# A change to a kernel

A Trainium2 kernel in raw Bass. Each change is traced through the code before it is run; then its result is given, and at the end why.

## The inputs

From the reference program:

~~~python
kernel_name = 'mk_gnn_ffn_d4_gnn_r64_41c606'
~~~

The reference program's inputs, by name, type and shape:

~~~text
x: float32 [128, 512]
src: int32 [2048]
dst: int32 [2048]
edge_weight: float32 [2048]
L0_gnn_emb_1: float32 [512, 128]
L0_gnn_emb_2: float32 [512, 128]
L0_gnn_alpha_p: float32 [1]
L0_gnn_beta_p: float32 [1]
L0_ffn_Wg: float32 [512, 8]
L0_ffn_W1: float32 [8, 512, 1024]
L0_ffn_b1: float32 [8, 1024]
L0_ffn_W2: float32 [8, 1024, 512]
L0_ffn_b2: float32 [8, 512]
L1_gnn_eps: float32 []
L1_gnn_W1: float32 [512, 512]
L1_gnn_b1: float32 [512]
L1_gnn_W2: float32 [512, 512]
L1_gnn_b2: float32 [512]
L1_gnn_gamma: float32 [512]
L1_gnn_beta: float32 [512]
L1_ffn_Wr: float32 [512, 8]
L1_ffn_br: float32 [8]
L1_ffn_W1: float32 [8, 512, 32]
L1_ffn_b1: float32 [8, 32]
L1_ffn_W2: float32 [8, 32, 512]
L1_ffn_b2: float32 [8, 512]
L2_gnn_gate_W: float32 [512, 4]
L2_gnn_gate_b: float32 [4]
L2_gnn_Wl: float32 [4, 2, 512, 512]
L2_gnn_bl: float32 [4, 2, 512]
L2_gnn_Wr: float32 [4, 2, 512, 512]
L2_ffn_rw: float32 [7, 512]
L2_ffn_rb: float32 [7]
L2_ffn_w1: float32 [8, 512, 2048]
L2_ffn_b1: float32 [8, 2048]
L2_ffn_w2: float32 [8, 2048, 512]
L2_ffn_b2: float32 [8, 512]
L3_gnn_Wq: float32 [512, 512]
L3_gnn_Wk: float32 [512, 512]
L3_gnn_Wv: float32 [512, 512]
L3_gnn_Wo: float32 [512, 512]
L3_gnn_ln1_g: float32 [512]
L3_gnn_ln1_b: float32 [512]
L3_gnn_ln2_g: float32 [512]
L3_gnn_ln2_b: float32 [512]
L3_gnn_W1: float32 [512, 32]
L3_gnn_b1: float32 [32]
L3_gnn_W2: float32 [32, 512]
L3_gnn_b2: float32 [512]
L3_ffn_gate_w: float32 [8, 512]
L3_ffn_w1: float32 [8, 1024, 512]
L3_ffn_w2: float32 [8, 512, 1024]
L3_ffn_sg_gate: float32 [1024, 512]
L3_ffn_sg_up: float32 [1024, 512]
L3_ffn_sg_down: float32 [512, 1024]
~~~

## The kernel

This version passes the check below. Parts that the changes do not touch are left out, as marked.

~~~python
from contextlib import ExitStack
import concourse.bass as bass
from concourse import mybir
P = 128
D = 512
KC = D // P
NE = 2048
EC = NE // P
# ... lines 9 to 19 stand in the diff
HEADS = 8
DK = D // HEADS
H1 = 32
LN_EPS = 1e-5
MASKED = -1e30
# ... lines 25 to 29 left out
AX_X = mybir.AxisListType.X
G_L0F = 0
G_L1G = G_L0F + 32
G_L2G = G_L1G + 2
G_L2F = G_L2G + 16
G_L3G = G_L2F + 64
# ... lines 36 to 48 stand in the diff
        if s < 2:
            return self.g0 + s
# ... lines 51 to 58 stand in the diff
    return 16 * (g // RAW_SLOTS + 1)
NORMED = ["l0g", "l0f", "l1g", "l1g_out", "l1f", "l2g", "l2f", "l3g", "l3g_mid", "l3g_out", "l3f"]
# ... lines 61 to 73 left out
def nth(stage, tag):
    return STAGES[stage].index(tag) + 1
# ... lines 76 to 81 left out
def gnn_ffn_kernel(nc, A, out):
    with ExitStack() as ctx:
        def sb(name, shape, dt=F32):
            return ctx.enter_context(nc.sbuf_tensor(name, shape, dt))
# ... lines 86 to 88 left out
        def sm(name):
            if name not in named:
                named[name] = ctx.enter_context(nc.semaphore("s_" + name))
            return named[name]
        raw = sb("raw", [P, RAW_SLOTS, KC, D])
        w_hi = sb("w_hi", [P, SPLIT_SLOTS, KC, D], F32R)
        w_lo = sb("w_lo", [P, SPLIT_SLOTS, KC, D], F32R)
        X = sb("X", [P, D])
        XN = sb("XN", [P, D])
        XT = sb("XT", [P, KC, P])
        x_hi = sb("x_hi", [P, KC, P], F32R)
        x_lo = sb("x_lo", [P, KC, P], F32R)
        h = sb("h", [P, 2, D])
        hT_hi = sb("hT_hi", [P, 2, KC, P], F32R)
        hT_lo = sb("hT_lo", [P, 2, KC, P], F32R)
# ... lines 104 to 107 left out
        scratch = sb("scratch", [P, 4 * D])
# ... lines 109 to 113 left out
        sel_all = sb("sel_all", [P, E8, P], F32R)
        iota_t = sb("iota_t", [P, P])
        ident = sb("ident", [P, P])
        c_sd = sb("c_sd", [P, P])
# ... lines 118 to 124 stand in the diff
        ends_i = sb("ends_i", [P, 3, EC], I32)
        ends = sb("ends", [P, 2, EC])
# ... lines 127 to 135 left out
        scal = sb("scal", [P, 3])
        ab = sb("ab", [P, 2])
        gates = sb("gates", [P, 16])
        gT = sb("gT", [E8, P])
        row = sb("row", [P, 8, E8])
        st = sb("st", [P, 6])
        mv = sb("mv", [P, 2])
# ... lines 143 to 148 stand in the diff
        edge_weight = ends_i[:, 2].bitcast(F32)
        weight_hot = affine[:].rearrange("p c n -> p (c n)").rearrange("p (k n) -> p k n", n=P)
# ... lines 151 to 157 stand in the diff
        weighted = side[:].rearrange("p c n -> p (c n)")
        values = scratch[:, 2 * D:2 * D + HEADS * (DK + 1)].rearrange("p (h d) -> p h d", d=DK + 1)
        pre = [bank("pre0"), bank("pre1")]
        tp = bank("tp")
        y = [bank("y0"), bank("y1")]
# ... lines 163 to 168 stand in the diff
        chunk_done = sm("chunk_done")
# ... lines 170 to 174 left out
        widened = sm("widened")
        bias_seeded = sm("bias_seeded")
        dve_link = sm("dve_link")
        def wait_rounded(engine, g, quarters=4, it=None):
            engine.wait_ge(w_hi_ready, at(4 * g + quarters, 32, it))
        def wait_split(engine, g, quarters=4, it=None):
# ... lines 181 to 248 left out
        def _(pool):
            n = [0]
            def link(ins):
                n[0] += 1
                ins.then_inc(sm("pool_link"), 1)
                pool.wait_ge(sm("pool_link"), n[0])
            link(pool.memset(ident[:], 0.0))
# ... lines 256 to 267 stand in the diff
            link(pool.memset(tri[:], 1.0))
            link(pool.affine_select(out=tri[:], in_=tri[:], compare_op=ALU.is_gt, fill=0.0, base=0,
                                    pattern=[[1, E8], [-1, E8]], channel_multiplier=0))
# ... lines 271 to 273 left out
            link(pool.affine_select(out=half[:, 0:1], in_=half[:, 0:1], compare_op=ALU.is_gt, fill=0.0, base=-7,
                                    pattern=[[0, 1]], channel_multiplier=1))
            pool.affine_select(out=half[:, 1:2], in_=half[:, 1:2], compare_op=ALU.is_gt, fill=-1.0, base=8,
                               pattern=[[0, 1]], channel_multiplier=-1).then_inc(sm("half"), 1)
            def widen(pipe, s):
                e, part = divmod(s, pipe.U if pipe.U == 4 else 2)
                bias_row = l0_bias_row(e) if pipe is L0F else l2_bias_row(e)
                n = pipe.widened + s - WIDE_SLOTS
                if n > 0:
                    pool.wait_ge(widened, n)
# ... lines 284 to 300 stand in the diff
                        pool.wait_ge(sm("l0_bias_in"), 16 * (E8 - WIDE_SLOTS // 2))
                    else:
                        pool.wait_ge(sm("l2_bias_in"), 16 * (E8 - WIDE_SLOTS // 4))
                    pool.wait_ge(sm("rstd"), nth("rstd", tag))
# ... lines 305 to 309 left out
        def _(act):
# ... lines 311 to 314 left out
            def round_chunk(g, it=None):
                if g >= CHUNKS:
                    return
                if g >= SPLIT_SLOTS or it is not None:
                    act.wait_ge(chunk_done, at(g - SPLIT_SLOTS + 1, 8, it))
                act.wait_ge(landed[g % RAW_SLOTS], at(arrived(g), 16, it))
                act.activation(w_hi[:, g % SPLIT_SLOTS], raw[:, g % RAW_SLOTS], ACT.Copy).then_inc(w_hi_ready, 4)
            def round_half(g, first):
                if first == 0:
                    act.wait_ge(chunk_done, g - SPLIT_SLOTS + 1)
                    act.wait_ge(landed[g % RAW_SLOTS], arrived(g))
                part = slice(first, first + 2)
                act.activation(w_hi[:, g % SPLIT_SLOTS, part], raw[:, g % RAW_SLOTS, part], ACT.Copy).then_inc(
                    w_hi_ready, 2)
# ... lines 329 to 331 left out
            def plain_x(tag, ready):
                for part in range(2):
                    act.wait_ge(sm(ready), half_of(ready, tag, part))
                    copy_turned(part, XT).then_inc(sm("xt32"), 1)
            def round_x(tag, plain):
                for part in range(2):
                    act.wait_ge(sm("xt"), half_of("xt", tag, part))
                    copy_turned(part, x_hi).then_inc(sm("xhi"), 1)
                if plain:
                    plain_x(tag, "xlo")
            def round_turned(ready, bank_ap, dst, done):
                act.wait_ge(sm(ready), 1)
                act.activation(dst, bank_ap[:].rearrange("p (c n) -> p c n", n=P), ACT.Copy).then_inc(sm(done), 1)
            def round_halves(ready, dst, done):
                for part in range(2):
                    act.wait_ge(sm(ready), part + 1)
                    copy_turned(part, dst).then_inc(sm(done), 1)
# ... lines 349 to 355 stand in the diff
                            round_chunk(g + AHEAD, it)
                        g += 1
                    if pipe.lead and s == 1:
                        round_chunk(g + AHEAD)
                    if 1 <= s <= pipe.n:
                        high_turned(s, it)
                    if s < pipe.n:
                        activate(s, it)
                    if s >= 2:
# ... lines 365 to 371 stand in the diff
                    act.activation(h[:, s % 2], pre[s % 2][:], pipe.act).then_inc(
                        sm("gate_ready") if s < pipe.lead else h_ready, 1)
                def high_turned(s, it=None):
                    act.wait_ge(h_turned, at(pipe.turned + s, 4, it))
                    act.activation(hT_hi[:, (s - 1) % 2], tp[:].rearrange("p (c n) -> p c n", n=P),
                                   ACT.Copy).then_inc(hT_hi_ready, 1)
                for s in range(4):
                    step(s)
                loops = pipe.loops() - (1 if pipe.biased is not None else 0)
                with act.Fori(0, loops) as it:
                    for s in range(4, 8):
                        step(s, it)
                for s in range(4 + 4 * loops, pipe.n + 2):
                    step(s)
# ... lines 386 to 389 left out
            def seed_bias(pipe, s, it=None):
# ... lines 391 to 394 left out
                else:
                    act.wait_ge(widened, at(pipe.widened + s - WIDE_SLOTS + 1, 4, it))
                act.activation(pre[s % 2][:], bias_wide[:, s % WIDE_SLOTS], ACT.Copy).then_inc(bias_seeded, 1)
            def weigh_hots(ks):
                for k in ks:
# ... lines 400 to 428 stand in the diff
            act.wait_ge(sm("bias_zero"), 1)
            act.wait_ge(sm("half"), 1)
            act.wait_ge(sm("bl_in"), 32)
            act.activation(bias_hl[0:16, :], l2g_raw, ACT.Copy).then_inc(sm("bias_hi"), 1)
            act.activation(l2g_raw, l2g_raw, ACT.Copy, scale=half[:, 0:1]).then_inc(sm("bias_hi"), 1)
# ... lines 434 to 438 left out
            for cols in COL_HALVES:
                act.activation(h[:, 0, cols], pre[0][:, cols], ACT.Relu).then_inc(sm("l1g_h"), 1)
            round_halves("l1g_hT", hT_hi[:, 0], "l1g_hThi")
            round_chunk(G_L1G + 2)
            round_chunk(G_L1G + 3)
# ... lines 444 to 449 stand in the diff
                small(l2_bias_row(e), A["L2_ffn_b1"][e:e + 1, :], "l2_bias_in")
            small(b2[0:E8, :], A["L2_ffn_b2"], "b2_l2")
            round_x("l2g", True)
# ... lines 453 to 458 left out
            for s in range(E4 + 2):
# ... lines 460 to 473 left out
                if s >= 2:
# ... lines 475 to 480 left out
                    act.activation(weighted[:, (s % 2) * D:(s % 2 + 1) * D], y[s % 2][:], ACT.Relu,
                                   scale=gates[:, s - 2:s - 1]).then_inc(sm("l2g_out"), 1)
# ... lines 483 to 485 left out
            def leaf_sigmoid():
                act.wait_ge(sm("l2f_tree"), 1)
                act.activation(row[:, 1, 0:7], row[:, 0, 0:7], ACT.Sigmoid).then_inc(sm("l2f_p"), 1)
# ... lines 489 to 495 stand in the diff
                small(affine[:, i], A[name].partition_broadcast(P), "affine_l3")
            small(b2[0:32, :], A["L3_gnn_W2"], "l3_small_in")
            small(b2[32:33, :], A["L3_gnn_b2"].rearrange("(a n) -> a n", a=1), "l3_small_in")
            round_chunk(G_L3G + 2)
# ... lines 500 to 508 stand in the diff
                act.wait_ge(sm("l3g_centred"), p + 1)
                act.activation(scratch[:, p * D:p * D + D], scratch[:, p * D:p * D + D], ACT.Exp).then_inc(
# ... lines 511 to 513 left out
            act.wait_ge(chunk_done, G_L3G + 3)
            act.wait_ge(sm("l3g_scores"), 1)
            act.activation(values[:, :, 0:DK], y[0][:].rearrange("p (h d) -> p h d", d=DK), ACT.Copy).then_inc(
# ... lines 517 to 537 stand in the diff
                wait_rounded(pe, g, 4, it)
                for i, (xs, ws, k) in enumerate(passes):
                    if high is not None and i in (0, KC // 2):
                        pe.wait_ge(high[0], high[1] + i // (KC // 2))
                    if i == KC:
# ... lines 543 to 548 stand in the diff
            def turn(dst, src, done, n=KC):
                for c in range(n):
                    last = pe.transpose(dst[:, c * P:(c + 1) * P], src[:, c * P:(c + 1) * P], ident[:])
                last.then_inc(done, 1)
            def turn_half(src, part, done):
                for c in range(2):
                    col = (2 * part + c) * P
                    last = pe.transpose(turned[part][:, c * P:(c + 1) * P], src[:, col:col + P], ident[:])
                last.then_inc(done, 1)
            def keep_clock(n):
                for _ in range(n):
                    pe.transpose(wt[1][:, 0:P], ident[:], ident[:])
# ... lines 561 to 577 left out
            def pipeline(pipe, router, seeded, between=None):
                def step(s, it=None):
# ... lines 580 to 582 left out
                    if s == 0:
                        high = (sm("xhi"), half_of("xhi", pipe.tag, 0))
                        low = (sm("xlo"), half_of("xlo", pipe.tag, 1))
                    if s < pipe.lead:
                        product(g, pre[s % 2][:], x_hi, x_lo, True, True, low=low, high=high)
                        if s == 0:
                            router()
                        product(g + 1, y[s % 2][:], x_hi, x_lo, True, True)
                    elif s < pipe.n:
# ... lines 592 to 600 stand in the diff
                    if 1 <= s <= pipe.n:
                        if s - 1 < pipe.lead:
# ... lines 603 to 626 left out
            def weighted_edges(ks):
                for k in ks:
                    pe.wait_ge(sm("src_ready"), k + 1)
                    pe.wait_ge(sm("weight_ready"), k + 1)
                    pe.matmul(y[0][:, 0:P], src_hot[:, k], weight_hot[:, k], start=k == 0,
                              stop=k == EC - 1).then_inc(sm("weighed"), 1)
            def counted_edges(ks):
                for k in ks:
# ... lines 635 to 643 stand in the diff
                for c in range(KC):
# ... lines 645 to 658 stand in the diff
            pe.wait_ge(sm("l0g_aTs"), 1)
            pe.matmul(tp[:, 0:P], mat_a[:], mat_b[:], start=True, stop=True).then_inc(sm("l0g_a2"), 1)
# ... lines 661 to 665 left out
            pe.matmul(wt[1][:, 0:P], agg2[:], mat_1[:], start=False, stop=True).then_inc(sm("l0g_m3"), 1)
            pe.matmul(y[0][:, 0:P], diag[:], mat_b[:], start=True, stop=False)
# ... lines 668 to 679 stand in the diff
                    pe.transpose(ms[:, 0:P], c_sd[:], ident[:]).then_inc(sm("c_dsT"), 1)
            turn_x("l0f")
# ... lines 682 to 732 left out
            for s in range(E4 + 2):
# ... lines 734 to 754 left out
                if s >= 2:
# ... lines 756 to 763 left out
                    product(g + 1, y[s % 2][:], aggT_hi[:, agg_slot(s - 2)], aggT_lo[:, agg_slot(s - 2)], False, True,
                            low=(sm("l2g_agg_lo"), s - 1))
# ... lines 766 to 769 left out
            turn_x("l3g")
            product(G_L3G, pre[0][:], x_hi, x_lo, True, True, low=(sm("xlo"), half_of("xlo", "l3g", 1)),
                    high=(sm("xhi"), half_of("xhi", "l3g", 0)))
# ... lines 773 to 790 stand in the diff
                    i = 4 * p + j
                    last = pe.transpose((tp, y[1])[p][:, j * P:(j + 1) * P], scratch[:, i * P:(i + 1) * P], ident[:])
                last.then_inc(sm("l3g_pT"), 1)
# ... lines 794 to 805 left out
            pe.wait_ge(sm("l3g_ones"), 1)
# ... lines 807 to 817 stand in the diff
                turn_half(h[:, 1], part, sm("l3g_midT"))
            pe.wait_ge(sm("l3_small_in"), 64)
            for c in range(KC):
                if c % 2 == 0:
                    pe.wait_ge(sm("l3g_midTs"), c // 2 + 1)
                last = pe.matmul(ms[0:32, 0:P], l3w1[:, c], XT[:, c], start=c == 0, stop=c == KC - 1)
# ... lines 824 to 833 left out
        def _(dve):
            n = [0]
            def link(ins):
                n[0] += 1
                ins.then_inc(dve_link, 1)
                dve.wait_ge(dve_link, n[0])
            def chunks4(ap):
                return ap[:].rearrange("p (c n) -> p c n", n=P)
# ... lines 842 to 847 stand in the diff
                                                op1=ALU.mult)
            def times_rstd_plus(dst, src, add):
                return dve.scalar_tensor_tensor(out=dst, in0=src, scalar=rstd[:, 1:2], in1=add, op0=ALU.mult,
# ... lines 851 to 867 left out
            def low_halves(ready, hi, lo, done):
                for part in range(2):
                    dve.wait_ge(sm(ready), part + 1)
                    low_half(part, hi, lo).then_inc(sm(done), 1)
# ... lines 872 to 881 stand in the diff
                i = g % SPLIT_SLOTS
                wait_rounded(dve, g, 4, it)
                dve.tensor_tensor(w_lo[:, i], raw[:, g % RAW_SLOTS], w_hi[:, i].bitcast(F32),
                                  ALU.subtract).then_inc(w_lo_ready, 4)
            def split_part(g, first, n):
                wait_rounded(dve, g, first + n)
                part = slice(first, first + n)
                dve.tensor_tensor(w_lo[:, g % SPLIT_SLOTS, part], raw[:, g % RAW_SLOTS, part],
                                  w_hi[:, g % SPLIT_SLOTS, part].bitcast(F32), ALU.subtract).then_inc(w_lo_ready, n)
# ... lines 891 to 901 left out
            def logits_in(tag, E, bias=None):
                dve.wait_ge(sm("logits"), nth("logits", tag))
                if bias is None:
                    link(dve.tensor_copy(row[:, 0, 0:E], ms[:, 0:E]))
                else:
                    return dve.tensor_tensor(row[:, 0, 0:E], ms[:, 0:E], rbias[:, bias, 0:E], ALU.add)
            def negative_max(tag, E):
                link(dve.reduce_max(row[:, 7, 2:3], row[:, 0, 0:E], AX_X))
                dve.tensor_scalar(row[:, 7, 0:1], row[:, 7, 2:3], -1.0, None, ALU.mult).then_inc(sm("max"), 1)
            def softmax_top(tag, E, k):
                dve.wait_ge(sm("exp"), nth("exp", tag))
                link(dve.reciprocal(row[:, 7, 3:4], row[:, 7, 1:2]))
                link(dve.tensor_scalar(row[:, 2, 0:E], row[:, 1, 0:E], row[:, 7, 3:4], None, ALU.mult))
                top(row[:, 2, 0:E], E, k, row[:, 2, 0:E], gates[:, 0:E]).then_inc(sm("gates"), 1)
# ... lines 916 to 922 stand in the diff
                        router()
# ... lines 924 to 929 left out
                    if 1 <= s <= pipe.n:
                        dve.wait_ge(hT_hi_ready, at(pipe.turned + s, 4, it))
                        dve.tensor_tensor(hT_lo[:, (s - 1) % 2], chunks4(tp), hT_hi[:, (s - 1) % 2].bitcast(F32),
                                          ALU.subtract).then_inc(hT_lo_ready, 1)
                    if s < pipe.lead:
                        dve.wait_ge(sm("gate_ready"), s + 1)
                        dve.wait_ge(chunk_done, pipe.chunk(s) + 2)
# ... lines 937 to 942 stand in the diff
                        split_chunk(g + AHEAD, it)
                    if s == 3 and seeded:
                        dve.wait_ge(sm("seed"), nth("seed", pipe.tag))
                        dve.tensor_tensor(X[:], X[:], wt[0][:], ALU.add).then_inc(y_summed, 1)
# ... lines 947 to 1002 left out
            dve.tensor_copy(mat_b[:], ms[:, 0:P]).then_inc(sm("l0g_aTs"), 1)
            dve.wait_ge(sm("l0g_diag"), 1)
            dve.tensor_tensor(mat_1[:], mat_a[:], diag[:], ALU.add).then_inc(sm("l0g_m1"), 1)
            dve.wait_ge(sm("l0g_a2"), 1)
# ... lines 1007 to 1023 stand in the diff
                    link(dve.tensor_scalar(row[:, 3, 3:4], scal[:, 2:3], 1.0, None, ALU.add))
                    dve.wait_ge(sm("c_dsT"), 1)
# ... lines 1026 to 1036 stand in the diff
            split_chunk(G_L1G)
            low_x("l1g")
# ... lines 1039 to 1050 left out
            dve.wait_ge(chunk_done, G_L1G + 2)
            statistics("l1g_out", pre[1][:])
            link(centre_scale("l1g_out", XN[:], pre[1][:], affine[:, 0]))
# ... lines 1054 to 1060 stand in the diff
            dve.wait_ge(sm("gates"), nth("gates", "l1f"))
            dve.wait_ge(sm("l1f_pre"), 1)
            dve.scalar_tensor_tensor(out=h[:, 0, 0:256].rearrange("p (e n) -> p e n", n=H1),
                                     in0=pre[0][:, 0:256].rearrange("p (e n) -> p e n", n=H1), scalar=0.0,
# ... lines 1065 to 1081 stand in the diff
                dve.wait_ge(sm("l2g_agg_hi"), s)
                dve.tensor_tensor(aggT_lo[:, agg_slot(s - 1)], chunks4(wt[0]), aggT_hi[:, agg_slot(s - 1)].bitcast(F32),
                                  ALU.subtract).then_inc(sm("l2g_agg_lo"), 1)
            g = G_L2G
            for s in range(E4 + 2):
# ... lines 1087 to 1100 left out
                if s >= 2:
# ... lines 1102 to 1107 left out
                    dve.tensor_tensor(X[:], X[:], weighted[:, (s % 2) * D:(s % 2 + 1) * D], ALU.add).then_inc(
                        sm("l2g_summed"), 1)
                    g += 2
                if 1 <= s <= E4 and s != 3:
# ... lines 1112 to 1121 stand in the diff
                link(dve.tensor_copy(row[:, 3, 0:1], q[:, 0:1]))
                link(dve.tensor_copy(row[:, 3, 1:2], p[:, 0:1]))
                for width, (a, b) in ((2, (3, 4)), (4, (4, None))):
# ... lines 1125 to 1128 left out
                    last = dve.tensor_tensor(nxt[:, :, 1], leaf, p[:, width - 1:2 * width - 1], ALU.mult)
                    if b is None:
# ... lines 1131 to 1154 stand in the diff
                dve.wait_ge(sm("l3g_pT"), p + 1)
                dve.tensor_tensor(side[:, 2 * p:2 * p + 2].rearrange("p c n -> p (c n)").rearrange(
                    "p (c n) -> p c n", n=P), chunks4((tp, y[1])[p]), c_sd[:].unsqueeze(1).broadcast_to([P, 4, P]),
                    ALU.mult).then_inc(sm("l3g_pTs"), 1)
            for p in range(2):
                hs = slice(4 * p, 4 * p + 4)
                dve.wait_ge(sm("l3g_av"), p + 1)
# ... lines 1162 to 1173 stand in the diff
            dve.wait_ge(sm("affine_l3"), 64)
            link(centre_scale("l3g_mid", h[:, 1], h[:, 1], affine[:, 0]))
            dve.wait_ge(sm("rstd"), nth("rstd", "l3g_mid"))
# ... lines 1177 to 1196 stand in the diff
                negative_max("l3f", E8)
                dve.wait_ge(sm("exp"), nth("exp", "l3f"))
# ... lines 1199 to 1209 left out
def _in_order(ups, downs, lead=0):
# ... lines 1211 to 1263 left out
~~~

## The check

Each version is built for the chip and then run in the instruction-level simulator with its race detector on. The run must end, and the outputs must be finite and agree with the reference within bounds. A version can fail by a data race, a semaphore race, a deadlock, NaN or inf, wrong values, a read of memory that it has not written, or a refusal by the build. The simulator fills memory that was never written with NaN and refuses most reads of bytes that still belong to an earlier tile.

## Change 1, to the kernel above

~~~diff
--- before.py
+++ after.py
@@ -9,11 +9,11 @@
 RAW_SLOTS = 8
 SPLIT_SLOTS = 4
 WIDE_SLOTS = 4
-BRIDGE = {"l0g": 0, "l0f": 0, "l1g": 20, "l1f": 37, "l2g": 23, "l2f": 30, "l3g": 28, "l3f": 14}
+BRIDGE = {"l0g": 14, "l0f": 0, "l1g": 20, "l1f": 37, "l2g": 23, "l2f": 30, "l3g": 28, "l3f": 14}
 BRIDGE_L3G_OUT = (15, 33)
 HOT_GROUP = 4
-HOTS_AHEAD = 2
-COUNTS_AHEAD = 5
+HOTS_AHEAD = 10
+COUNTS_AHEAD = 12
 AHEAD = 2
 E8 = 8
 E4 = 4
@@ -36,13 +36,13 @@
 G_L3F = G_L3G + 4
 CHUNKS = G_L3F + 38
 class Pipe:
-    def __init__(self, tag, g0, n, per_expert, turned, summed, act, lead=0, biased=None, widened=None, rounded=0):
+    def __init__(self, tag, g0, n, per_expert, turned, summed, act, lead=0, biased=None, widened=None, rounded=0, routed=1):
         self.tag, self.g0, self.n, self.U = tag, g0, n, per_expert
         self.turned = turned
         self.summed = summed
         self.act, self.lead = act, lead
         self.biased, self.widened = biased, widened
-        self.rounded = rounded
+        self.rounded, self.routed = rounded, routed
     def chunk(self, s):
         if self.lead:
             return self.g0 + 2 * s if s <= self.n else self.g0 + 2 * self.n + (s - self.n)
@@ -51,8 +51,8 @@
         return self.g0 + 2 * (s - 1) if s <= self.n else self.g0 + 2 * self.n - 1
     def loops(self):
         return (self.n - 4) // 4
-L0F = Pipe("l0f", G_L0F, 16, 2, 0, 1, ACT.Gelu_apprx_tanh, biased=0, widened=0, rounded=1)
-L2F = Pipe("l2f", G_L2F, 32, 4, 16, 1 + 8 + 1, ACT.Gelu, biased=16, widened=16 - WIDE_SLOTS)
+L0F = Pipe("l0f", G_L0F, 16, 2, 0, 1, ACT.Gelu_apprx_tanh, biased=0, widened=0, rounded=2, routed=0)
+L2F = Pipe("l2f", G_L2F, 32, 4, 16, 1 + 8 + 1, ACT.Gelu, biased=16, widened=16 - WIDE_SLOTS, rounded=2, routed=0)
 L3F = Pipe("l3f", G_L3F, 18, 2, 16 + 32, 1 + 8 + 1 + 16, ACT.Silu, lead=2)
 COL_HALVES = [slice(0, D // 2), slice(D // 2, D)]
 def arrived(g):
@@ -118,7 +118,8 @@
         c_ds = sb("c_ds", [P, P])
         agg1 = sb("agg1", [P, P])
         agg2 = sb("agg2", [P, P])
-        pen = sb("pen", [P, P])
+        pen = sb("pen", [P, P], F32R)
+        ident_r = sb("ident_r", [P, P], F32R)
         mat_a = sb("mat_a", [P, P])
         mat_b = sb("mat_b", [P, P])
         tri = sb("tri", [P, E8, E8])
@@ -143,6 +144,8 @@
         rstd = sb("rstd", [P, 2])
         mhalf = sb("mhalf", [P, 1])
         half = sb("half", [16, 2])
+        warm = sb("warm", [P, 1])
+        sel_cols = sb("sel_cols", [P, E8])
         opener = sb("opener", [1, D], mybir.dt.bfloat16)
         src_hot = raw[:, RAW_SLOTS - 2].rearrange("p c n -> p (c n)").rearrange("p (k n) -> p k n", n=P)
         dst_hot = raw[:, RAW_SLOTS - 1].rearrange("p c n -> p (c n)").rearrange("p (k n) -> p k n", n=P)
@@ -151,7 +154,7 @@
         diag = agg1
         mat_1 = c_ds
         mat_3 = mat_a
-        mat_5T = pen
+        mat_5T = mat_b
         l2g_raw = scratch[0:16, 0:D]
         late_rows = affine[:].rearrange("p c n -> p (c n)")
         cmp = mat_b[:].rearrange("p (a n) -> p a n", a=2)
@@ -163,6 +166,8 @@
         wt = [bank("wt0"), bank("wt1")]
         ms = bank("ms")
         turned = [tp, wt[0]]
+        k_turned = [y[1], ms]
+        scored = [pre[0], wt[0]]
         landed = [sm(f"landed{i}") for i in range(RAW_SLOTS)]
         w_hi_ready = sm("w_hi_ready")
         w_lo_ready = sm("w_lo_ready")
@@ -256,12 +261,11 @@
             link(pool.affine_select(out=ident[:], in_=ident[:], compare_op=ALU.not_equal, fill=1.0, base=0,
                                     pattern=[[-1, P]], channel_multiplier=1))
             link(pool.memset(mhalf[:], -0.5))
-            link(pool.memset(opener[:], 0.0))
             pool.iota(iota_t[:], pattern=[[1, P]], base=0, channel_multiplier=0,
                       allow_small_or_imprecise_dtypes=True).then_inc(sm("consts"), 1)
+            pool.memset(opener[:], 0.0).then_inc(sm("opener"), 1)
             def inv_std(tag):
-                pool.wait_ge(sm("var"), nth("var", tag))
-                link(pool.tensor_scalar(rstd[:, 0:1], mv[:, 1:2], LN_EPS, None, ALU.add))
+                pool.wait_ge(sm("var_eps"), nth("var", tag))
                 pool.tensor_tensor(rstd[:, 1:2], rstd[:, 0:1], mhalf[:], ALU.pow).then_inc(sm("rstd"), 1)
             inv_std("l0g")
             pool.wait_ge(sm("src_ready"), EC)
@@ -284,17 +288,8 @@
                 pool.wait_ge(bias_seeded, pipe.biased + s - WIDE_SLOTS + 1)
                 pool.partition_broadcast(bias_wide[:, s % WIDE_SLOTS], bias_row[:, part * D:(part + 1) * D],
                                          channels=P).then_inc(widened, 1)
-            def selectors():
-                flat = sel_all[:].rearrange("p e n -> p (e n)")
-                link(pool.memset(flat.bitcast(F32), 0.0))
-                link(pool.affine_select(out=flat, in_=flat.bitcast(F32), compare_op=ALU.not_equal, fill=1.0, base=0,
-                                        pattern=[[-1, E8], [0, P]], channel_multiplier=1))
-                pool.affine_select(out=flat, in_=flat.bitcast(F32), compare_op=ALU.not_equal, fill=1.0, base=-E8,
-                                   pattern=[[-1, E8], [0, P]], channel_multiplier=1).then_inc(sm("sel_all"), 1)
             for tag in NORMED[1:]:
                 inv_std(tag)
-                if tag == "l1g":
-                    selectors()
                 pipe = {"l0f": L0F, "l2f": L2F}.get(tag)
                 if pipe is not None:
                     if pipe is L0F:
@@ -349,7 +344,7 @@
             def pipeline(pipe, after0):
                 def step(s, it=None):
                     g = pipe.chunk(s)
-                    if pipe.lead and s == 0:
+                    if s == 0 and (pipe.lead or pipe.routed == 0):
                         after0()
                     if s < pipe.n:
                         if not (pipe.lead and s == 0) and s >= pipe.rounded:
@@ -365,7 +360,7 @@
                         round_chunk(g + AHEAD, it)
                     if pipe.biased is not None and s + 2 < pipe.n:
                         seed_bias(pipe, s + 2, it)
-                    if s == 1 and not pipe.lead:
+                    if s == 1 and pipe.routed == 1 and not pipe.lead:
                         after0()
                 def activate(s, it=None):
                     act.wait_ge(chunk_done, at(pipe.chunk(s) + 1, 8, it))
@@ -400,29 +395,35 @@
                     act.wait_ge(sm("dst_ready"), k + 1)
                     act.activation(weight_hot[:, k], dst_hot[:, k], ACT.Copy, scale=edge_weight[:, k:k + 1]).then_inc(
                         sm("weight_ready"), 1)
+            act.wait_ge(sm("consts"), 1)
+            act.activation(warm[:], mhalf[:], ACT.Exp)
+            act.wait_ge(sm("scal_in"), 16)
+            act.activation(ab[:], scal[:, 0:2], ACT.Exp).then_inc(sm("ab"), 1)
             act.wait_ge(sm("edges_in"), 16)
             weigh_hots(range(4))
             plain_x("l0g", "xt")
-            weigh_hots(range(4, 10))
-            act.wait_ge(sm("scal_in"), 16)
-            act.activation(ab[:], scal[:, 0:2], ACT.Exp).then_inc(sm("ab"), 1)
+            weigh_hots(range(4, 8))
             for i, scale in enumerate((-1.0, 1.0)):
                 act.wait_ge(sm("l0g_x12"), i + 1)
                 act.activation(h[:, 0, i * P:(i + 1) * P], pre[i][:, 0:P], ACT.Copy, scale=scale).then_inc(
                     sm("l0g_x12s"), 1)
+                if i == 0:
+                    weigh_hots(range(8, 10))
             weigh_hots(range(10, EC))
             act.wait_ge(sm("min"), 1)
             act.activation(mat_b[:], mat_a[:], ACT.Exp, scale=-1.0, bias=row[:, 0, 0:1],
                            accum_out=row[:, 0, 1:2]).then_inc(sm("exp"), 1)
             round_chunk(0)
             round_chunk(1)
-            round_chunk(2)
             act.wait_ge(sm("pre_opened"), 2)
             seed_bias(L0F, 0)
             seed_bias(L0F, 1)
             act.wait_ge(sm("counted"), EC)
             act.activation(c_sd[:], y[1][:, 0:P], ACT.Copy).then_inc(sm("c_sd"), 1)
-            round_x("l0f", True)
+            round_chunk(2)
+            round_x("l0f", False)
+            plain_x("l0f", "xt")
+            round_chunk(3)
             pipeline(L0F, lambda: exp_logits("l0f", E8))
             act.wait_ge(bias_seeded, L0F.n)
             wide_loads(act, "L2_ffn_b1")
@@ -444,6 +445,13 @@
             plain_x("l1f", "xt")
             act.wait_ge(sm("l1f_hT"), 1)
             act.activation(h[:, 1, 0:2 * P], tp[:, 0:2 * P], ACT.Copy).then_inc(sm("l1f_hTs"), 1)
+            act.activation(iota_t[:], c_ds[:], ACT.Relu, scale=-1.0, bias=1.0).then_inc(sm("unlinked"), 1)
+            act.wait_ge(sm("sel_cols"), 1)
+            act.activation(sel_all[:], sel_cols[:].unsqueeze(2).broadcast_to([P, E8, P]), ACT.Copy).then_inc(
+                sm("sel_all"), 1)
+            act.wait_ge(sm("unlinked"), 1)
+            act.activation(pen[:], iota_t[:], ACT.Copy, scale=MASKED)
+            act.activation(ident_r[:], ident[:], ACT.Copy).then_inc(sm("ident_r"), 1)
             small_done = sm("l1f_done")
             act.wait_ge(small_done, 1)
             for e in range(4, E8):
@@ -489,7 +497,10 @@
             act.wait_ge(sm("l2g_h"), E4)
             seed_bias(L2F, 0)
             seed_bias(L2F, 1)
-            round_x("l2f", True)
+            round_chunk(G_L2F + AHEAD)
+            round_x("l2f", False)
+            round_chunk(G_L2F + 1 + AHEAD)
+            plain_x("l2f", "xlo")
             pipeline(L2F, leaf_sigmoid)
             act.wait_ge(widened, L2F.widened + L2F.n - WIDE_SLOTS)
             for i, name in enumerate(("L3_gnn_ln1_g", "L3_gnn_ln1_b", "L3_gnn_ln2_g", "L3_gnn_ln2_b")):
@@ -500,9 +511,10 @@
             round_chunk(G_L3G + 3)
             round_x("l3g", False)
             act.wait_ge(chunk_done, G_L3G + 1)
-            act.activation(h[:, 0], pre[0][:], ACT.Copy).then_inc(sm("l3g_q"), 1)
+            act.activation(h[:, 0], pre[0][:], ACT.Copy, scale=DK ** -0.5).then_inc(sm("l3g_q"), 1)
             act.wait_ge(chunk_done, G_L3G + 2)
-            act.activation(h[:, 1], pre[1][:], ACT.Copy).then_inc(sm("l3g_k"), 1)
+            for cols in COL_HALVES:
+                act.activation(h[:, 1, cols], pre[1][:, cols], ACT.Copy).then_inc(sm("l3g_k"), 1)
             act.wait_ge(sm("l3g_qT"), 1)
             act.activation(scratch[:, 2 * D:3 * D], tp[:], ACT.Copy).then_inc(sm("l3g_qTs"), 1)
             def exp_half(p):
@@ -517,21 +529,21 @@
                 sm("l3g_v"), 1)
             exp_half(1)
             round_half(G_L3F, 2)
-            round_turned("l3g_aT", tp, hT_hi[:, 0], "l3g_aThi")
+            round_halves("l3g_aT", hT_hi[:, 0], "l3g_aThi")
             round_half(G_L3F + 1, 0)
+            round_half(G_L3F + 1, 2)
+            round_half(G_L3F + 2, 0)
+            round_half(G_L3F + 2, 2)
             round_halves("l3g_midT", XT, "l3g_midTs")
-            round_half(G_L3F + 1, 2)
             act.wait_ge(sm("l3g_f1"), 1)
             act.activation(fT[0:32, :], ms[0:32, 0:P], ACT.Relu, bias=l3b1[:, 0:1]).then_inc(sm("l3g_f1s"), 1)
-            round_half(G_L3F + 2, 0)
-            round_half(G_L3F + 2, 2)
             round_half(G_L3F + 3, 0)
             round_half(G_L3F + 3, 2)
             round_x("l3f", True)
             pipeline(L3F, lambda: exp_logits("l3f", E8))
         @block.tensor
         def _(pe):
-            def product(g, dst, xs_hi, xs_lo, start, stop, it=None, seeded=False, low=None, high=None):
+            def product(g, dst, xs_hi, xs_lo, start, stop, it=None, seeded=False, low=None, high=None, between=None):
                 hi, lo = w_hi[:, g % SPLIT_SLOTS], w_lo[:, g % SPLIT_SLOTS]
                 passes = [(xs_hi, hi, k) for k in range(KC)] + [(xs_hi, lo, k) for k in range(KC)] + [
                     (xs_lo, hi, k) for k in range(KC)]
@@ -543,6 +555,8 @@
                         wait_split(pe, g, 4, it)
                     if i == 2 * KC and low is not None:
                         pe.wait_ge(low[0], low[1])
+                    if i == KC and between is not None:
+                        between()
                     last = pe.matmul(dst, xs[:, k], ws[:, k], start=start and i == 0,
                                      stop=stop and i == len(passes) - 1, skip_group_check=seeded)
                 last.then_inc(chunk_done, 1)
@@ -592,9 +606,10 @@
                         biased = pipe.biased is not None
                         if biased:
                             pe.wait_ge(bias_seeded, at(pipe.biased + s + 1, 4, it))
-                        product(g, pre[s % 2][:], x_hi, x_lo, not biased, True, it, biased, low, high)
+                        inner = router if s == 0 and pipe is L0F else None
+                        product(g, pre[s % 2][:], x_hi, x_lo, not biased, True, it, biased, low, high, inner)
                         g += 1
-                    if s == 0 and not pipe.lead:
+                    if s == 0 and not pipe.lead and pipe is not L0F:
                         router()
                     if s == 3 and seeded:
                         turn_gates(pipe.tag, E8)
@@ -635,9 +650,7 @@
                     pe.wait_ge(sm("dst_ready"), k + 1)
                     pe.matmul(y[1][:, 0:P], src_hot[:, k], dst_hot[:, k], start=k == 0, stop=k == EC - 1).then_inc(
                         sm("counted"), 1)
-            weighted_edges(range(HOTS_AHEAD))
             turn_x("l0g")
-            weighted_edges(range(HOTS_AHEAD, HOTS_AHEAD + 3))
             pe.wait_ge(sm("xt32"), half_of("xt32", "l0g", 1))
             pe.wait_ge(sm("emb_in"), 16)
             for i in range(2):
@@ -645,14 +658,18 @@
                     last = pe.matmul(pre[i][:, 0:P], side[:, c, i * P:(i + 1) * P], XT[:, c],
                                      start=c == 0, stop=c == KC - 1)
                 last.then_inc(sm("l0g_x12"), 1)
-            weighted_edges(range(HOTS_AHEAD + 3, 10))
+            weighted_edges(range(HOTS_AHEAD - 2))
             pe.wait_ge(sm("l0g_x12s"), 2)
             pe.matmul(ms[:, 0:P], h[:, 0, 0:P], h[:, 0, P:2 * P], start=True, stop=True).then_inc(sm("l0g_sim"), 1)
-            weighted_edges(range(10, EC))
+            weighted_edges(range(HOTS_AHEAD - 2, HOTS_AHEAD))
+            for k in range(HOTS_AHEAD, EC):
+                weighted_edges([k])
+                counted_edges([k - HOTS_AHEAD])
+            pe.wait_ge(sm("opener"), 1)
             for bank_ap in pre:
                 pe.matmul(bank_ap[:], opener[0:1, 0:P], opener[0:1, :], start=True, stop=True).then_inc(
                     sm("pre_opened"), 1)
-            counted_edges(range(COUNTS_AHEAD))
+            counted_edges(range(EC - HOTS_AHEAD, COUNTS_AHEAD))
             pe.wait_ge(sm("l0g_a"), 1)
             pe.transpose(ms[:, 0:P], mat_a[:], ident[:]).then_inc(sm("l0g_aT"), 1)
             counted_edges(range(COUNTS_AHEAD, COUNTS_AHEAD + 2))
@@ -668,12 +685,11 @@
             pe.matmul(y[0][:, 0:P], ident[:], diag[:], start=False, stop=False)
             pe.wait_ge(sm("l0g_m3s"), 1)
             pe.matmul(y[0][:, 0:P], mat_3[:], agg2[:], start=False, stop=True).then_inc(sm("l0g_m5"), 1)
-            counted_edges(range(COUNTS_AHEAD + 2, COUNTS_AHEAD + 4))
+            counted_edges(range(COUNTS_AHEAD + 2, EC))
             pe.wait_ge(sm("l0g_m5s"), 1)
             for bank_ap, cols in zip((wt[0], tp), COL_HALVES):
                 pe.matmul(bank_ap[:, 0:D // 2], mat_5T[:], XN[:, cols], start=True, stop=True).then_inc(
                     sm("l0g_out"), 1)
-            counted_edges(range(COUNTS_AHEAD + 4, EC))
             def graph_matrices(s):
                 if s == L0F.n:
                     pe.wait_ge(sm("c_sd"), 1)
@@ -773,18 +789,29 @@
             product(G_L3G + 1, pre[1][:], x_hi, x_lo, True, True)
             pe.wait_ge(sm("l3g_q"), 1)
             turn(tp, h[:, 0], sm("l3g_qT"))
-            pe.wait_ge(sm("l3g_k"), 1)
-            turn(y[1], h[:, 1], sm("l3g_kT"))
-            keep_clock(6)
-            pe.wait_ge(sm("l3g_qTs"), 1)
-            pe.wait_ge(sm("l3g_kTs"), 1)
-            for j in range(HEADS // 2):
-                for p in range(2):
-                    rows = slice(p * DK, (p + 1) * DK)
-                    last = pe.matmul(pre[p][:, j * P:(j + 1) * P], scratch[rows, 2 * D + j * P:2 * D + (j + 1) * P],
-                                     scratch[rows, 3 * D + j * P:3 * D + (j + 1) * P], start=True, stop=True)
-            last.then_inc(sm("l3g_scores"), 1)
-            product(G_L3G + 2, y[0][:], x_hi, x_lo, True, True)
+            pe.wait_ge(sm("ident_r"), 1)
+            for dst in scored:
+                pe.matmul(dst[:].rearrange("p (c n) -> p c n", n=P), ident_r[:],
+                          pen[:].unsqueeze(1).broadcast_to([P, 4, P]), start=True, stop=True)
+            for part in range(2):
+                pe.wait_ge(sm("l3g_k"), part + 1)
+                for c in range(2):
+                    col = (2 * part + c) * P
+                    last = pe.transpose(k_turned[part][:, c * P:(c + 1) * P], h[:, 1, col:col + P], ident[:])
+                last.then_inc(sm("l3g_kT"), 1)
+            def scores():
+                pe.wait_ge(sm("l3g_qTs"), 1)
+                for j in range(HEADS // 2):
+                    if j % 2 == 0:
+                        pe.wait_ge(sm("l3g_kTs"), j // 2 + 1)
+                    for p in range(2):
+                        rows = slice(p * DK, (p + 1) * DK)
+                        last = pe.matmul(scored[p][:, j * P:(j + 1) * P],
+                                         scratch[rows, 2 * D + j * P:2 * D + (j + 1) * P],
+                                         scratch[rows, 3 * D + j * P:3 * D + (j + 1) * P], start=False, stop=True,
+                                         skip_group_check=True)
+                last.then_inc(sm("l3g_scores"), 1)
+            product(G_L3G + 2, y[0][:], x_hi, x_lo, True, True, between=scores)
             def turn_exps(p):
                 pe.wait_ge(sm("l3g_exp"), p + 1)
                 for j in range(HEADS // 2):
@@ -807,11 +834,11 @@
             weigh_values(0)
             weigh_values(1)
             keep_clock(6)
-            pe.wait_ge(sm("l3g_a"), 2)
-            turn(tp, h[:, 0], sm("l3g_aT"))
-            keep_clock(3)
-            pe.wait_ge(sm("l3g_aThi"), 1)
-            product(G_L3G + 3, pre[1][:], hT_hi[:, 0], hT_lo[:, 0], True, True, low=(sm("l3g_aTlo"), 1))
+            for part in range(2):
+                pe.wait_ge(sm("l3g_a"), part + 2)
+                turn_half(h[:, 0], part, sm("l3g_aT"))
+            product(G_L3G + 3, pre[1][:], hT_hi[:, 0], hT_lo[:, 0], True, True, low=(sm("l3g_aTlo"), 2),
+                    high=(sm("l3g_aThi"), 1))
             keep_clock(32)
             for part in range(2):
                 pe.wait_ge(sm("l3g_mid"), part + 1)
@@ -842,6 +869,8 @@
             def statistics(tag, src):
                 link(dve.bn_stats(st[:], src))
                 dve.bn_aggr(mv[:], st[:]).then_inc(sm("var"), 1)
+                dve.wait_ge(sm("var"), nth("var", tag))
+                dve.tensor_scalar(rstd[:, 0:1], mv[:, 1:2], LN_EPS, None, ALU.add).then_inc(sm("var_eps"), 1)
             def centre_scale(tag, dst, src, gamma):
                 dve.wait_ge(sm("var"), nth("var", tag))
                 return dve.scalar_tensor_tensor(out=dst, in0=src, scalar=mv[:, 0:1], in1=gamma, op0=ALU.subtract,
@@ -872,10 +901,6 @@
             def low_turned(ready, bank_ap, hi, dst, done):
                 dve.wait_ge(sm(ready), 1)
                 dve.tensor_tensor(dst, chunks4(bank_ap), hi.bitcast(F32), ALU.subtract).then_inc(sm(done), 1)
-            def split_quarter(g, q):
-                wait_rounded(dve, g)
-                dve.tensor_tensor(w_lo[:, g, q], raw[:, g, q], w_hi[:, g, q].bitcast(F32),
-                                  ALU.subtract).then_inc(w_lo_ready, 1)
             def split_chunk(g, it=None):
                 if g >= CHUNKS:
                     return
@@ -916,7 +941,7 @@
             def copy_gates(tag):
                 dve.wait_ge(sm("gT"), nth("gT", tag))
                 dve.tensor_copy(gT[:], ms[0:E8, 0:P]).then_inc(sm("gTs"), 1)
-            def pipeline(pipe, router, per_gate, seeded, between=None):
+            def pipeline(pipe, router, per_gate, seeded, between=None, early=None):
                 def step(s, it=None):
                     g = pipe.chunk(s)
                     if pipe.lead and s == 0:
@@ -937,6 +962,8 @@
                         dve.tensor_tensor(h[:, s % 2], h[:, s % 2], y[s % 2][:], ALU.mult).then_inc(sm("shared_ready"), 1)
                     if s == 1:
                         split_chunk(g + AHEAD) if pipe.lead else router()
+                    if s == 0 and early is not None:
+                        early()
                     if s % 2 == 0 and s >= 4:
                         add_pair((s - 4) // 2, it)
                     if s >= 2 and g + AHEAD not in (G_L1G, G_L1G + 1, G_L3G + 1):
@@ -1007,17 +1034,19 @@
             dve.tensor_copy(agg2[:], tp[:, 0:P]).then_inc(sm("l0g_a2s"), 1)
             dve.wait_ge(sm("l0g_m3"), 1)
             dve.tensor_copy(mat_3[:], wt[1][:, 0:P]).then_inc(sm("l0g_m3s"), 1)
+            split_part(0, 0, 1)
             dve.wait_ge(sm("l0g_m5"), 1)
             dve.tensor_copy(mat_5T[:], y[0][:, 0:P]).then_inc(sm("l0g_m5s"), 1)
+            split_part(0, 1, 1)
             for part, cols in enumerate(COL_HALVES):
                 dve.wait_ge(sm("l0g_out"), part + 1)
                 link(dve.tensor_tensor(X[:, cols], X[:, cols], (wt[0], tp)[part][:, 0:D // 2], ALU.add))
                 link(dve.bn_stats(st_halves[:, part], X[:, cols]))
             dve.bn_aggr(mv[:], st_halves[:].rearrange("p a b -> p (a b)")).then_inc(sm("var"), 1)
-            split_quarter(0, 0)
+            dve.wait_ge(sm("var"), nth("var", "l0f"))
+            dve.tensor_scalar(rstd[:, 0:1], mv[:, 1:2], LN_EPS, None, ALU.add).then_inc(sm("var_eps"), 1)
             normalise_x("l0f")
-            split_quarter(0, 1)
-            split_quarter(0, 2)
+            split_part(0, 2, 2)
             def graph_matrices(s):
                 if s == L0F.n:
                     dve.wait_ge(sm("scal_in"), 16)
@@ -1026,11 +1055,11 @@
                     dve.scalar_tensor_tensor(out=agg1[:], in0=ident[:], scalar=row[:, 3, 3:4], in1=ms[:, 0:P],
                                              op0=ALU.mult, op1=ALU.add).then_inc(sm("agg1"), 1)
             low_x("l0f")
-            split_quarter(0, 3)
-            split_chunk(1)
+            split_part(1, 0, 2)
+            logits_in("l0f", E8)
+            negative_max("l0f", E8)
+            split_part(1, 2, 2)
             def route_l0():
-                logits_in("l0f", E8)
-                negative_max("l0f", E8)
                 softmax_top("l0f", E8, 2)
             pipeline(L0F, route_l0, 1, True, graph_matrices)
             layer_norm("l1g")
@@ -1054,7 +1083,8 @@
             dve.wait_ge(sm("rstd"), nth("rstd", "l1g_out"))
             link(times_rstd_plus(X[:], XN[:], X[:]))
             layer_norm("l1f")
-            split_chunk(G_L1G + 2)
+            dve.tensor_tensor(sel_cols[:], ident[:, 0:E8], ident[:, E8:2 * E8], ALU.add).then_inc(sm("sel_cols"), 1)
+            split_part(G_L1G + 2, 0, 2)
             dve.wait_ge(sm("rbias_in"), 48)
             link(logits_in("l1f", E8, 0))
             top(row[:, 0, 0:E8], E8, 1, row[:, 5, 0:E8], gates[:, 0:E8]).then_inc(sm("gates"), 1)
@@ -1065,17 +1095,17 @@
                                      in1=gates[:, 0:E8].unsqueeze(2).broadcast_to([P, E8, H1]), op0=ALU.max,
                                      op1=ALU.mult).then_inc(sm("l1f_h"), 1)
             copy_gates("l1f")
-            link(dve.tensor_scalar(pen[:], c_ds[:], 1.0, None, ALU.min))
-            link(dve.tensor_scalar(pen[:], pen[:], -MASKED, MASKED, ALU.mult, ALU.add))
             dve.wait_ge(sm("bias_hi"), 2)
             hl = bias_hl[0:16, :]
             dve.scalar_tensor_tensor(out=hl, in0=hl.bitcast(F32), scalar=half[:, 1:2], in1=l2g_raw, op0=ALU.mult,
                                      op1=ALU.add).then_inc(sm("bl_split"), 1)
-            split_chunk(G_L1G + 3)
+            split_part(G_L1G + 2, 2, 2)
+            split_part(G_L1G + 3, 0, 3)
             dve.wait_ge(sm("l1f_y"), 1)
             dve.tensor_tensor(X[:], X[:], y[0][:], ALU.add).then_inc(sm("l1f_done"), 1)
             dve.wait_ge(sm("l1f_done"), 1)
             layer_norm("l2g")
+            split_part(G_L1G + 3, 3, 1)
             low_x("l2g")
             low_turned("l2g_xagghi", y[0], aggT_hi[:, 0], aggT_lo[:, 0], "l2g_xagglo")
             def low_agg(s):
@@ -1112,10 +1142,12 @@
                     low_agg(s)
             dve.wait_ge(sm("l2g_summed"), E4)
             layer_norm("l2f")
-            split_chunk(G_L2F + 1)
+            split_part(G_L2F + 1, 0, 2)
             low_x("l2f")
+            split_part(G_L2F + 1, 2, 2)
+            def leaf_logits():
+                logits_in("l2f", 7, 2).then_inc(sm("l2f_tree"), 1)
             def route_tree():
-                logits_in("l2f", 7, 2).then_inc(sm("l2f_tree"), 1)
                 dve.wait_ge(sm("l2f_p"), 1)
                 p, q = row[:, 1, 0:7], row[:, 2, 0:7]
                 link(dve.tensor_scalar(q, p, -1.0, 1.0, ALU.mult, ALU.add))
@@ -1131,24 +1163,22 @@
                         last.then_inc(sm("gates"), 1)
                     else:
                         link(last)
-            pipeline(L2F, route_tree, 2, True)
+            pipeline(L2F, route_tree, 2, True, early=leaf_logits)
             layer_norm("l3g")
             split_chunk(G_L3G + 1)
             low_x("l3g")
             split_chunk(G_L3G + 2)
             split_chunk(G_L3G + 3)
-            dve.wait_ge(sm("l3g_kT"), 1)
-            dve.tensor_copy(scratch[:, 3 * D:4 * D], y[1][:]).then_inc(sm("l3g_kTs"), 1)
-            split_part(G_L3F, 0, 2)
+            for part in range(2):
+                dve.wait_ge(sm("l3g_kT"), part + 1)
+                dve.tensor_copy(scratch[:, 3 * D + part * 2 * P:3 * D + (part + 1) * 2 * P],
+                                k_turned[part][:, 0:2 * P]).then_inc(sm("l3g_kTs"), 1)
             dve.wait_ge(sm("l3g_scores"), 1)
             S = scratch[:, 0:2 * D].rearrange("p (i n) -> p i n", n=P)
             for p in range(2):
                 hs = slice(4 * p, 4 * p + 4)
-                link(dve.scalar_tensor_tensor(out=S[:, hs], in0=chunks4(pre[p]), scalar=DK ** -0.5,
-                                              in1=pen[:].unsqueeze(1).broadcast_to([P, 4, P]), op0=ALU.mult,
-                                              op1=ALU.add))
-                link(dve.reduce_max(row[:, 0, hs], S[:, hs], AX_X))
-                dve.tensor_tensor(S[:, hs], S[:, hs], row[:, 0, hs].unsqueeze(2).broadcast_to([P, 4, P]),
+                link(dve.reduce_max(row[:, 0, hs], chunks4(scored[p]), AX_X))
+                dve.tensor_tensor(S[:, hs], chunks4(scored[p]), row[:, 0, hs].unsqueeze(2).broadcast_to([P, 4, P]),
                                   ALU.subtract).then_inc(sm("l3g_centred"), 1)
             dve.memset(values[:, :, DK:DK + 1], 1.0).then_inc(sm("l3g_ones"), 1)
             for p in range(2):
@@ -1162,12 +1192,13 @@
                 sums = pre[p][:, 0:4 * (DK + 1)].rearrange("t (j d) -> t j d", d=DK + 1)
                 link(dve.tensor_scalar(row[:, 2, hs].unsqueeze(2), sums[:, :, DK:DK + 1], 1e-30, None, ALU.max))
                 link(dve.reciprocal(row[:, 3, hs], row[:, 2, hs]))
-                dve.tensor_tensor(h[:, 0].rearrange("t (j p d) -> t p j d", p=2, d=DK)[:, p], sums[:, :, 0:DK],
-                                  row[:, 3, hs].unsqueeze(2).broadcast_to([P, 4, DK]), ALU.mult).then_inc(
-                    sm("l3g_a"), 1)
-                split_part(G_L3F, 2 + p, 1)
-            low_turned("l3g_aThi", tp, hT_hi[:, 0], hT_lo[:, 0], "l3g_aTlo")
-            split_part(G_L3F + 1, 0, 2)
+                weighed = h[:, 0].rearrange("t (j p d) -> t p j d", p=2, d=DK)[:, p]
+                for js in [slice(0, 4)] if p == 0 else [slice(0, 2), slice(2, 4)]:
+                    dve.tensor_tensor(weighed[:, js], sums[:, js, 0:DK], row[:, 3, hs][:, js].unsqueeze(2).broadcast_to(
+                        [P, js.stop - js.start, DK]), ALU.mult).then_inc(sm("l3g_a"), 1)
+            split_part(G_L3F, 0, 1)
+            low_halves("l3g_aThi", hT_hi[:, 0], hT_lo[:, 0], "l3g_aTlo")
+            split_part(G_L3F, 1, 3)
             dve.wait_ge(chunk_done, G_L3G + 4)
             link(dve.tensor_tensor(h[:, 1], XN[:], pre[1][:], ALU.add))
             statistics("l3g_mid", h[:, 1])
@@ -1177,20 +1208,19 @@
             for cols in COL_HALVES:
                 times_rstd_plus(h[:, 1, cols], h[:, 1, cols], affine[:, 1, cols]).then_inc(sm("l3g_mid"), 1)
             link(dve.tensor_tensor(X[:], X[:], affine[:, 3], ALU.add))
-            split_part(G_L3F + 1, 2, 2)
+            split_part(G_L3F + 1, 0, 4)
             dve.wait_ge(sm("l3g_mid"), 2)
             dve.wait_ge(sm("l3g_f2"), 1)
             link(dve.tensor_tensor(h[:, 1], h[:, 1], y[0][:], ALU.add))
             statistics("l3g_out", h[:, 1])
             link(centre_scale("l3g_out", h[:, 1], h[:, 1], affine[:, 2]))
-            split_part(G_L3F + 2, 0, 1)
             dve.wait_ge(sm("rstd"), nth("rstd", "l3g_out"))
             link(times_rstd_plus(X[:], h[:, 1], X[:]))
             statistics("l3f", X[:])
-            split_part(G_L3F + 2, 1, 1)
             normalise_x("l3f")
-            split_part(G_L3F + 2, 2, 2)
+            split_part(G_L3F + 2, 0, 1)
             low_x("l3f")
+            split_part(G_L3F + 2, 1, 3)
             split_part(G_L3F + 3, 0, 4)
             def route_l3():
                 logits_in("l3f", E8)
~~~

### Trace

1. The diff, in order.
 - BRIDGE["l0g"] goes 0→14, HOTS_AHEAD 2→10, COUNTS_AHEAD 5→12.
 - Pipe gains `routed`; L0F and L2F get rounded=2, routed=0.
 - `pen` becomes F32R; `ident_r`, `warm` and `sel_cols` are new; `mat_5T` moves from pen to mat_b. Banks are regrouped as `k_turned` = y[1], ms and `scored` = pre[0], wt[0].
 - Pool: `opener` gets its own semaphore, the epsilon add leaves, `selectors` goes.
 - Act: warm/ab come first, hots are regrouped, chunks are rounded earlier, plain_x("l0f","xt") is new, sel_all/pen/ident_r are built, q is scaled, k and aT go in halves.
 - PE: `between`, regrouped edges, mask matmuls, half turns.
 - DVE: var_eps, split_part in place of split_quarter, early logits, scores read from PSUM.

2. Edge ranges. weighted: 0..7, 8..9, then k=10..15. counted: k-10 = 0..5, then range(6,12), (12,14), (14,16). Each index occurs once and start/stop fall at 0 and 15. The two groups stay open in y[0] and y[1], which are separate banks. Act weighs 0..3, 4..7, 8..9, 10..15. PE needs eight before it waits `l0g_x12s` 2, and Act supplies eight before x12s; dst_ready 10 was already demanded before x12s in the old order. No cycle shows.

3. Does the first PE instruction touch ident too early? turn_x("l0g") now precedes weighted_edges. Its XN depends on rstd, which Pool raises after the linked ident writes, so the turning itself is ordered. Where BRIDGE is spent, and whether a `consts` wait stands before it, lies in lines left out. That stays undecided.

4. Opener. Pool's memset increments "opener"; PE waits 1 before both opening matmuls. pre[0] and pre[1] had Act readers, covered by `l0g_x12s` 2. Closed.

5. mat_5T = mat_b. PE's `pe.matmul(y[0]..., diag, mat_b)` precedes the increment of l0g_m5; DVE waits l0g_m5 and only then writes mat_b. l0g_out follows l0g_m5s, and later `cmp` uses come after DVE waits l0g_out. No reader loses its bytes.

6. Epsilon on DVE. `bn_aggr...then_inc(var)`, wait var, `rstd[:,0:1]` written, var_eps incremented; Pool waits var_eps at the same ordinal. The l0f path, which bypasses `statistics`, has its own add. The l0g call is in lines left out. The next write of rstd[:,0:1] follows DVE's wait on the previous rstd, after Pool's read. Sound for every printed tag.

7. Rounding counts. L0F: chunks 0,1,2,3 are rounded first; steps 0 and 1 skip; s=2 has g=2 and rounds 4. L2F: G_L2F+2 and G_L2F+3 precede the pipeline, waiting chunk_done G_L2F-1 and G_L2F; both counts come from L2G products that end before l2f's x turn. s=2 rounds G_L2F+4. The w_hi_ready order is kept. split_part totals: chunk 0 is 1+1+2, chunk 1 is 2+2, G_L1G+2 is 2+2, G_L1G+3 is 3+1, G_L2F+1 is 2+2, G_L3F 1+3, G_L3F+1 4, G_L3F+2 1+3. Each makes 4.

8. L0F routing inside product 0. PE at i=KC waits for the split of chunk 0 (DVE finishes it before low_x), then router needs xt32 from Act's plain_x, which needs only xt. DVE then does low_x, the first half of split 1, logits, max, and then the second half of split 1. Act's step 0 waits max and DVE's route_l0 at s=1 waits exp. The order is acyclic. For L2F, `leaf_logits` at s=0 raises l2f_tree after PE's router at s=0; Act waits it in its own step 0, before activate(0). PE reaches that router without activate(0), so this closes as well.

9. Does plain_x("l0f","xt") collide with low_x? Act copies turned[0], turned[1] to x_hi, then again turned[0], turned[1] to XT. DVE reads turned[0] after xhi part 0 and turned[1] after xhi part 1. The old form waited "xlo". Now Act's second reads and DVE's reads of tp and wt[0] have no mutual order. The bytes are only read, so no value depends on the order as data, but the Trainium skill's PSUM page says ScalarE-read with VectorE-read of one bank and quadrant raises a collision. By time, DVE's 256-column read of turned[0] starts when Act begins turned[1] and overlaps little with the return to turned[0]. The hazard is real on silicon; whether the check's detector counts two reads is not shown. It remains the main risk.

10. Selectors. sel_cols = ident[:,0:8] + ident[:,8:16]: partition e and partition e+8 both have 1 in column e, as the two affine_selects gave. Broadcasting over 128 gives [P,8,128]; Act writes F32R. The consumers' lines are mostly left out; the 16-row bias_hl belongs to L2G, after l1f.

11. Mask. iota_t = relu(1-c_ds), pen = -1e30 times that: edge 0, no edge -1e30, the old values. iota_t's hot-building reads precede counted EC, waited by Act. pen is written just ahead of ident_r on Act; the Trainium skill calls that queue strict FIFO, and PE waits ident_r. Both matmul operands are F32R written by a rounding copy, and [P,4,P] fills 512 columns, one bank.

12. Scores. The start=True mask matmul sets the bits in pre[0] and wt[0]; the start=False scores add to them. pre[0] was freed by l3g_q, wt[0] by xlo of l3g. Row tiles 0 and 64 write different banks. Scaling q by 0.125 is exact. `between` writes neither y[0] nor its bits. kTs 1 and 2 cover scratch columns for j=0,1 and j=2,3. DVE reads only after l3g_scores, and weigh_values(0) overwrites pre[0] after centred and exp.

13. Output halves. l3g_a: p=0 gives 1, p=1 js 0:2 gives 2, js 2:4 gives 3. Part 0 reads columns 0..255 at 2, part 1 reads 256..511 at 3. pre[1] is rewritten after 3, so its sums are read. `high` waits 1 then 2, `low` 2. Act's G_L3F+2 rounding needs chunk_done G_L3G+3, already reached without the fourth product, so no cycle arises.

14. Weighing: values, counts and waits agree wherever printed. The riskiest new access is the second Act read of tp/wt[0] in step 9; xhi/xt order the data, yet nothing separates the two readers. The hidden bridge of step 3 comes next. Since no writer is involved in step 9, a pass is the likelier forecast, with a bank conflict the chief alternative.

Verdict before the run: it passes the check (chance of passing: 62 in 100).

### Result

The version failed with a data race.

~~~text
PsumBankConflict: PSUM bank conflict (core 0): Activation READ(tp) and the earlier DVE READ(tp) both use PSUM bank 2, partitions 0-31, and nothing orders them: the earlier instruction is DVE instruction #44 and engine Activation is only synchronized with DVE instructions through #42.
Prior Instruction I-3414 : DVE TensorTensor wait:S[s_xhi]>=1 out=[dt.float32r@x_lo_set:[[512, 128], [1, 256]]] in=[dt.float32@tp_set:[[512, 128], [1, 256]], dt.float32@x_hi_set:[[512, 128], [1, 256]]] op=AluOpType.subtract  update:S[s_xlo]++1
Current Instruction I-461 : ACT Activation wait:S[s_xt]>=3 out=[dt.float32@XT_set:[[512, 128], [1, 256]]] in=[dt.float32@tp_set:[[512, 128], [1, 256]], 0, 1, 0] func=ActivationFunctionType.Copy  update:S[s_xt32]++1
~~~

## Trying a fix

Step 9 found this fault. In the message Activation I-461, waiting only `S[s_xt]>=3`, reads tp for XT; DVE #44, I-3414, reads it for x_lo, and Activation is synchronized only through #42. The second copy must wait for `xlo`, as l2f's already does.

~~~diff
--- before.py
+++ after.py
@@ -423,5 +423,5 @@
             round_chunk(2)
             round_x("l0f", False)
-            plain_x("l0f", "xt")
+            plain_x("l0f", "xlo")
             round_chunk(3)
             pipeline(L0F, lambda: exp_logits("l0f", E8))
~~~

Each XT copy now follows the DVE subtraction that read the same bank, so tp and wt[0] are both ordered. No cycle comes with it: `low_x` needs only xhi and earlier DVE work, while the router inside product 0 waits for xt32 but DVE asks for its logits only after `low_x`. The early stop leaves the later banks, the mask matmuls and the halved l3g turns untested, so a hidden second fault is the main doubt. Chance of passing: 77 in 100.

The patched version passed the check.

The pass confirms that the `xlo` wait removes the conflict and closes no cycle, and that the check finds no second fault behind it; the patched version was not run on a chip. This cures the fault. It gives up the overlap of the XT copies with DVE's subtraction, since the two l0f calls now equal `round_x("l0f", True)`. That `low_x` "needs only xhi and earlier DVE work" rests partly on left-out lines.

## Why change 1 failed

Two reads of one PSUM bank and quadrant by ScalarE and VectorE need an order between them although neither writes: that is the rule of the Trainium skill's PSUM page. Before the change `round_x("l0f", True)` expanded to `plain_x(tag, "xlo")`, so each copy into XT came after DVE's read.

On the chip, such reads at once raise `PSUM_COLLISION` and mostly return wrong data. Harm follows if the two overlap in time.

The trace in hindsight. Step 9 went wrong in its weighing, not in its finding. It named the pair, the old "xlo" wait and the page's rule that two reads collide. It then argued from time that the reads overlap little, and step 14 forecast a pass "Since no writer is involved". Timing orders nothing, and the page's rule needs no writer: "reads against reads included". Step 9's remark that no value depends on the order does not hold on the chip either, since colliding reads can return wrong data.

The printed code settled the cure as well: the same change keeps "xlo" at `plain_x("l2f", "xlo")`. The kernel before the change does use "xt" at `plain_x("l0g", "xt")`, but `round_x` is not called for l0g in the printed Act lines, so likely no DVE low half reads those banks there.

Step 8 called the L0F routing acyclic on the ground that xt32's copy "needs only xt", the very wait at fault. With "xlo" in its place the routing still closes no cycle, as the patched version's pass shows. The `split_part` totals of step 7 and the `l3g_a` counts of step 13 recount correctly.

To carry over. When a change swaps the semaphore that a PSUM read waits on, check whether the old wait also kept two engines' reads of one bank apart; two unordered reads of one bank and quadrant from ScalarE and VectorE are a conflict, as the PSUM skill page and this message both show.
